# A change to a kernel

A Trainium2 kernel in Tile. Each change is traced through the code before it is run; then its result is given, and at the end why.

## The inputs

The reference program's inputs, by name, type and shape:

~~~text
L0_attn_x: float32 [16, 256, 128]
L0_attn_Wq: float32 [1024, 128]
L0_attn_Wk: float32 [256, 128]
L0_attn_Wv: float32 [256, 128]
L0_attn_Wo: float32 [128, 1024]
L0_attn_qA: float32 [8, 128]
L0_attn_qB: float32 [1024, 8]
L0_attn_kA: float32 [8, 128]
L0_attn_kB: float32 [256, 8]
L0_attn_vA: float32 [8, 128]
L0_attn_vB: float32 [256, 8]
L0_attn_oA: float32 [8, 1024]
L0_attn_oB: float32 [128, 8]
L0_ffn_router_w: float32 [8, 128]
L0_ffn_router_b: float32 [8]
L0_ffn_lang_w: float32 [4, 128]
L0_ffn_lang_b: float32 [4]
L0_ffn_w1: float32 [8, 128, 512]
L0_ffn_b1: float32 [8, 512]
L0_ffn_w2: float32 [8, 512, 128]
L0_ffn_b2: float32 [8, 128]
L1_attn_W_qkv: float32 [128, 384]
L1_attn_b_qkv: float32 [384]
L1_attn_W_out: float32 [128, 128]
L1_attn_b_out: float32 [128]
L1_ffn_gw: float32 [128, 32]
L1_ffn_gb: float32 [32]
L1_ffn_w1: float32 [32, 128, 64]
L1_ffn_b1: float32 [32, 64]
L1_ffn_w3: float32 [32, 128, 64]
L1_ffn_b3: float32 [32, 64]
L1_ffn_w2: float32 [32, 64, 128]
L1_ffn_b2: float32 [32, 128]
L1_ffn_sw1: float32 [128, 128]
L1_ffn_sb1: float32 [128]
L1_ffn_sw3: float32 [128, 128]
L1_ffn_sb3: float32 [128]
L1_ffn_sw2: float32 [128, 128]
L1_ffn_sb2: float32 [128]
~~~

## The kernel

This version passes the check below. Parts that the changes do not touch are left out, as marked.

~~~python
import math
from contextlib import ExitStack
import concourse.bass as bass
import concourse.tile as tile
from concourse import mybir
from concourse.ap import dram_disjoint_views
from concourse._compat import with_exitstack
F32 = mybir.dt.float32
F32R = mybir.dt.float32r
BF16 = mybir.dt.bfloat16
I32 = mybir.dt.int32
U32 = mybir.dt.uint32
AF = mybir.ActivationFunctionType
ALU = mybir.AluOpType
AX = mybir.AxisListType
PSUM = bass.MemoryType.PSUM
DRAM = bass.MemoryType.DRAM
SP = mybir.EngineType.SP
P = 128
NB = 16
NT = 32
T = NT * P
D = 128
EPS = 1e-5
HQ, HKV, HD = 16, 4, 64
E0, K0, F0, SL0 = 8, 2, 512, 256
# ... lines 27 to 30 left out
E1, K1, F1, SL1 = 32, 4, 64, 128
S1 = T * K1 // SL1 + E1
R1 = T + SL1
W1 = 4 * F1 + 1
def bc(ap, shape):
    return ap.to_broadcast(shape)
@with_exitstack
def mk_kernel(ctx, tc, a, out, stop=None):
    nc = tc.nc
    V, A, G, PE = nc.vector, nc.scalar, nc.gpsimd, nc.tensor
    const = ctx.enter_context(tc.tile_pool(name="const", bufs=1))
    ps = ctx.enter_context(tc.tile_pool(name="ps", bufs=2, space=PSUM))
    class _Small:
        pool = None
        def tile(self, *args, **kw):
            return self.pool.tile(*args, **kw)
    small = _Small()
    def small_pool(c, name):
        small.pool = c.enter_context(tc.tile_pool(name=name, bufs=3))
    def bank(tag, shape):
        t = ps.tile([P, 512], F32, tag=tag, name=tag)
        n = 1
        for s in shape:
            n *= s
        v = t[:, :n]
        if len(shape) == 2:
            v = v.rearrange("p (a b) -> p a b", a=shape[0])
        elif len(shape) == 3:
            v = v.rearrange("p (a b c) -> p a b c", a=shape[0], b=shape[1])
        return v
    def load(name, shape, src, eng=None, dt=F32):
        t = const.tile(shape, dt, name=name, tag=name)
        (eng or nc.sync).dma_start(t, src)
        return t
    ident = load("ident", [P, P], a["c_ident"])
    x_sb = const.tile([P, NT, D], F32, name="x_sb")
# ... lines 67 to 69 left out
    upper = const.tile([P, P], BF16, name="upper")
    ones = const.tile([P, P], BF16, name="ones")
    V.memset(ones, 1.0)
    half = const.tile([P, 8], F32, name="half")
# ... lines 74 to 76 left out
    zero = const.tile([P, SL0 // P * D], F32, name="zero")
    V.memset(zero, 0.0)
    def layer_norm(src, tag, pool):
        st = small.tile([P, 2, 6], F32, name="st")
        mv = small.tile([P, 2, 2], F32, name="mv")
        rs = small.tile([P, 2], F32, name="rs")
        h = pool.tile([P, 2, D], F32, name=tag, tag=tag)
        for i in range(2):
            V.bn_stats(st[:, i, :], src[:, i, :])
            V.bn_aggr(mv[:, i, :], st[:, i, :])
        G.tensor_scalar(rs, mv[:, :, 1], EPS, None, ALU.add)
        G.tensor_tensor(rs, rs, half[:, 0:2], ALU.pow)
        for i in range(2):
            V.tensor_scalar(h[:, i, :], src[:, i, :], mv[:, i, 0:1], rs[:, i : i + 1],
                            ALU.subtract, ALU.mult)
        return h
    def transpose2(h, tag):
        pt = bank(tag, [2, P])
        for i in range(2):
            PE.transpose(pt[:, i, :], h[:, i, :], ident)
        return pt
    def split_T(h, pool, tag):
        pt = transpose2(h, "m")
        hi = pool.tile([P, 2, P], F32R, name=tag + "h", tag=tag + "h")
        lo = pool.tile([P, 2, P], F32R, name=tag + "l", tag=tag + "l")
        A.copy(hi, pt)
        V.tensor_tensor(lo, pt, hi.bitcast(F32), ALU.subtract)
        return hi, lo
    def split(pool, w, shape, name):
        hi = pool.tile(shape, F32R, name=name + "_h", tag=name + "_h")
        lo = pool.tile(shape, F32R, name=name + "_l", tag=name + "_l")
        A.copy(hi, w)
        V.tensor_tensor(lo, w, hi.bitcast(F32), ALU.subtract)
        return hi, lo
    def route_common(Ek, Kk, ix, carry, tabs, b, h, views, sfx):
        pos_all, posf_all, ixf_all = tabs
        ixf = ixf_all[:, 2 * b : 2 * b + 2, :]
        V.tensor_copy(ixf, ix[:, :, 0:Kk])
        oh = small.tile([P, 2, Kk, Ek], F32, name="oh" + sfx)
        for i in range(2):
            V.tensor_tensor(oh[:, i], bc(iota[:, None, 0:Ek], [P, Kk, Ek]),
                            bc(ixf[:, i, :, None], [P, Kk, Ek]), ALU.is_equal)
        mk = small.tile([P, 2, Ek], BF16, name="mk" + sfx)
        if Kk == 2:
            V.tensor_tensor(mk, oh[:, :, 0, :], oh[:, :, 1, :], ALU.add)
        else:
            with nc.allow_low_precision("0/1 counts are exact in bfloat16"):
                V.tensor_reduce(mk, oh.rearrange("p i k e -> p i e k"), AX.X, ALU.add)
        rk = bank("m", [3, Ek])
        PE.matmul(rk[:, 0, :], upper, mk[:, 0, :], start=True, stop=True)
        PE.matmul(rk[:, 1, :], upper, mk[:, 1, :], start=True, stop=False)
        PE.matmul(rk[:, 1, :], ones, mk[:, 0, :], start=False, stop=True)
        PE.matmul(rk[:, 2, :], ones, mk[:, 0, :], start=True, stop=False)
        PE.matmul(rk[:, 2, :], ones, mk[:, 1, :], start=False, stop=True)
        pf = small.tile([P, 2, Ek], F32, name="pf" + sfx)
        V.tensor_tensor(pf, rk[:, 0:2, :], bc(carry[:, None, :], [P, 2, Ek]), ALU.add)
        V.tensor_tensor(carry, rk[:, 2, :], carry, ALU.add)
        pm = small.tile([P, 2, Kk, Ek], F32, name="pm" + sfx)
        for i in range(2):
            V.tensor_tensor(pm[:, i], oh[:, i], bc(pf[:, i, None, :], [P, Kk, Ek]), ALU.mult)
        pr = posf_all[:, 2 * b : 2 * b + 2, :]
        V.tensor_reduce(pr, pm, AX.X, ALU.add)
        V.tensor_copy(pos_all[:, 2 * b : 2 * b + 2, :], pr)
        for i in range(2):
            for k in range(Kk):
                n = (2 * b + i) * Kk + k
                G.indirect_dma_start(
                    out=views[n],
                    out_offset=bass.IndirectOffsetOnAxis(
                        ap=pos_all[:, 2 * b + i, k : k + 1], axis=0),
                    in_=h[:, i, :], in_offset=None)
    def slot_table(Ek, Rk, SLk, Sk, carry, basev, views, nv0, sfx):
        sh = int(math.log2(SLk))
        ng = (Sk + P - 1) // P
        cur = small.tile([1, Ek], I32, name="cur" + sfx)
        V.tensor_copy(cur, carry[0:1, :])
        _, tails = nc.values_load_multi_w_load_instructions(
            cur[0:1, :], engines=[SP], min_val=0, max_val=Ek * Rk - SLk,
            skip_runtime_bounds_check_because="counts are at most the token count")
# ... lines 156 to 159 left out
        cnt = small.tile([P, Ek], F32, name="cnt" + sfx)
        V.tensor_tensor(cnt, carry, basev, ALU.subtract)
        V.tensor_scalar(cnt, cnt, float(SLk - 1), None, ALU.add)
        ci = small.tile([P, Ek], I32, name="ci" + sfx)
        V.tensor_copy(ci, cnt)
        V.tensor_scalar(ci, ci, sh, None, ALU.arith_shift_right)
        nt = small.tile([P, Ek], F32, name="nt" + sfx)
        V.tensor_copy(nt, ci)
        cum = small.tile([P, Ek], F32, name="cum" + sfx)
        one = small.tile([P, Ek], F32, name="one" + sfx)
        V.memset(one, 1.0)
        V.tensor_tensor_scan(cum, one, nt, 0.0, ALU.mult, ALU.add)
        dl = small.tile([P, Ek], F32, name="dl" + sfx)
        V.tensor_tensor(dl, cum, nt, ALU.subtract)
        V.scalar_tensor_tensor(dl, dl, float(SLk), basev, ALU.mult, ALU.subtract)
        tab = small.tile([P, ng, 2], F32, name="tab" + sfx)
        cmp = small.tile([P, ng, Ek], F32, name="cmp" + sfx)
        prod = small.tile([P, ng, Ek], F32, name="prod" + sfx)
        ev = small.tile([P, ng], F32, name="ev" + sfx)
        jv = small.tile([P, ng], F32, name="jv" + sfx)
        va = small.tile([P, ng], F32, name="va" + sfx)
# ... lines 181 to 191 left out
        tp = bank("m", [ng, 128])
        for g in range(ng):
            PE.transpose(tp[0:2, g, :], tab[:, g, :], ident)
        ti = small.tile([2, ng * P], I32, name="ti" + sfx)
        V.tensor_copy(ti, tp[0:2].rearrange("p a b -> p (a b)"))
        t1 = small.tile([1, ng * P], I32, name="tr" + sfx)
        nc.sync.dma_start(t1, ti[1:2, :])
        return [ti[0:1, :], t1], dl
    def y_positions(Ek, Kk, tabs, dl, sfx):
        pos_all, posf_all, ixf_all = tabs
        CH = 256 // Ek
        for c in range(NT * Kk // CH):
            sl = lambda t: t.rearrange("p t k -> p (t k)")[:, c * CH : (c + 1) * CH]
            oh = small.tile([P, CH, Ek], F32, name="yo" + sfx)
            V.tensor_tensor(oh, bc(iota[:, None, 0:Ek], [P, CH, Ek]),
                            bc(sl(ixf_all)[:, :, None], [P, CH, Ek]), ALU.is_equal)
            V.tensor_tensor(oh, oh, bc(dl[:, None, :], [P, CH, Ek]), ALU.mult)
            ad = small.tile([P, CH], F32, name="ya" + sfx)
            V.tensor_reduce(ad, oh, AX.X, ALU.add)
            V.tensor_tensor(sl(pos_all), sl(posf_all), ad, ALU.add)
    def slot_regs(rows, s, n, lim):
        vals = []
        for r, t in enumerate(rows):
            _, v = nc.values_load_multi_w_load_instructions(
                t[0:1, s : s + n], engines=[SP], min_val=0, max_val=lim[r],
                skip_runtime_bounds_check_because="slot tables are bounded by construction")
            vals.append(v)
        return vals
    xb0 = nc.dram_tensor("xb0", [E0 * R0 + SL0, D], F32, kind="Internal").ap()
    yb0 = nc.dram_tensor("yb0", [S0 * SL0, D], F32, kind="Internal").ap()
    xv0 = dram_disjoint_views(xb0, NT * K0 + E0 + 1)
    base0 = load("base0", [P, E0], a["c_base0"])
    carry0 = load("carry0", [P, E0], a["c_base0"])
    pos0 = const.tile([P, NT, K0], I32, name="pos0")
    posf0 = const.tile([P, NT, K0], F32, name="posf0")
    ixf0 = const.tile([P, NT, K0], F32, name="ixf0")
    tabs0 = (pos0, posf0, ixf0)
    wgt0 = const.tile([P, NT, K0], F32, name="wgt0")
    nc.sync.dma_start(
        xv0[NT * K0 + E0][E0 * R0 : E0 * R0 + SL0, :].rearrange("(p i) d -> p (i d)", p=P), zero)
    with ExitStack() as c0:
        wp = c0.enter_context(tc.tile_pool(name="w0", bufs=1))
        wqh = wp.tile([P, HQ * HD], F32R, name="wqh")
        wql = wp.tile([P, HQ * HD], F32R, name="wql")
        wkvh = wp.tile([P, 512], F32R, name="wkvh")
        wkvl = wp.tile([P, 512], F32R, name="wkvl")
        wo = wp.tile([P, 8, D], F32, name="wo")
        with tc.tile_pool(name="prep", bufs=1) as pp:
            def lt(name, shape, src):
                t = pp.tile(shape, F32, name=name, tag=name)
                nc.sync.dma_start(t, src)
                return t
# ... lines 244 to 274 left out
        wk = c0.enter_context(tc.tile_pool(name="wk0", bufs=2))
        w3 = c0.enter_context(tc.tile_pool(name="wk03", bufs=3))
        small_pool(c0, "sm0")
        def ld(name, shape, src):
            t = wp.tile(shape, F32, name=name, tag=name)
            nc.sync.dma_start(t, src)
            return t
        cq = ld("cq", [P, 2, HD], a["c_cq"])
        sq = ld("sq", [P, 2, HD], a["c_sq"])
        ck = ld("ck", [P, 2, HD], a["c_ck"])
        sk = ld("sk", [P, 2, HD], a["c_sk"])
        rw = ld("rw", [P, 12], a["rw"])
        rb = ld("rb", [P, 12], a["rb"])
        rdd = [nc.dram_tensor(f"rdd{i}", [4, 256], F32, kind="Internal").ap() for i in range(4)]
        def rope(src, nh, ct, st, i):
            t1 = wk.tile([P, nh, HD], F32, name="t1", tag="t1")
            t2 = wk.tile([P, nh, HD], F32, name="t2", tag="t2")
            q = wk.tile([P, nh, HD], F32, name="qr", tag="qr")
            V.tensor_tensor(t1, src, bc(ct[:, i, None, :], [P, nh, HD]), ALU.mult)
            V.tensor_tensor(t2[:, :, 0:32], src[:, :, 32:64],
                            bc(st[:, i, None, 0:32], [P, nh, 32]), ALU.mult)
            V.tensor_tensor(t2[:, :, 32:64], src[:, :, 0:32],
                            bc(st[:, i, None, 32:64], [P, nh, 32]), ALU.mult)
            G.tensor_tensor(q, t1, t2, ALU.add)
            return q
        def proj(hi, lo, i, wh, wl, c0_, n):
            pq = bank("m", [n])
            cs = slice(c0_, c0_ + n)
            PE.matmul(pq, hi[:, i, :], wh[:, cs], start=True, stop=False)
            PE.matmul(pq, lo[:, i, :], wh[:, cs], start=False, stop=False)
            PE.matmul(pq, hi[:, i, :], wl[:, cs], start=False, stop=True)
            return pq
        def l0_qkv(b):
            h = layer_norm(x_sb[:, 2 * b : 2 * b + 2, :], "h", wk)
            hi, lo = split_T(h, wk, "hT")
            t1all = wk.tile([P, HQ, 256], F32R, name="T1", tag="T1")
            kht = wk.tile([P, HKV, 256], F32R, name="KH", tag="KH")
            klt = wk.tile([P, HKV, 256], F32R, name="KL", tag="KL")
            vt = wk.tile([P, 2, 256], F32, name="VT", tag="VT")
            ks = []
            for i in range(2):
                pk = proj(hi, lo, i, wkvh, wkvl, 0, 512)
                A.copy(vt[:, i, :], pk[:, 256:512])
                k = rope(pk[:, 0:256].rearrange("p (h d) -> p h d", h=HKV), HKV, ck, sk, i)
                kh = wk.tile([P, HKV, 2, HD], F32, name="kh", tag="kh")
                kl = wk.tile([P, HKV, 2, HD], F32, name="kl", tag="kl")
                kb_ = bc(k[:, :, None, :], [P, HKV, 2, HD])
                A.copy(kh.bitcast(F32R), kb_)
                G.tensor_tensor(kl, kb_, kh, ALU.subtract)
                ks.append((kh, kl))
            for src, dst in ((0, kht), (1, klt)):
                for c in range(2):
                    pt = bank("m", [2, 2, P])
                    for hh in range(2):
                        for i in range(2):
                            PE.transpose(pt[:, hh, i, :], ks[i][src][:, 2 * c + hh, :, :]
                                         .rearrange("p a b -> p (a b)"), ident)
                    A.copy(dst[:, 2 * c : 2 * c + 2, :], pt.rearrange("p a b c -> p a (b c)"))
            for c in range(2):
                qs = []
                for i in range(2):
                    pq = proj(hi, lo, i, wqh, wql, c * 512, 512)
                    q = rope(pq.rearrange("p (h d) -> p h d", h=8), 8, cq, sq, i)
                    qsp = wk.tile([P, 8, 2, HD], F32, name="qs", tag=f"qs{i}")
                    A.copy(qsp[:, :, 0, :].bitcast(F32R), q)
                    G.tensor_tensor(qsp[:, :, 1, :], q, qsp[:, :, 0, :], ALU.subtract)
                    qs.append(qsp)
                for d in range(4):
                    pt = bank("m", [2, 2, P])
                    for hh in range(2):
                        for i in range(2):
                            PE.transpose(pt[:, hh, i, :], qs[i][:, 2 * d + hh, :, :]
                                         .rearrange("p a b -> p (a b)"), ident)
                    h0 = 8 * c + 2 * d
                    A.copy(t1all[:, h0 : h0 + 2, :], pt.rearrange("p a b c -> p a (b c)"))
            return t1all, kht, klt, vt
        def l0_heads(b, t1all, kht, klt, vt):
            ao = wk.tile([P, 8, 256], F32, name="ao", tag="ao")
            for g in range(HKV):
                den = small.tile([P, 2, 4], F32, name="den")
                av = bank("av", [2, 256])
                for hh in range(4):
                    h = 4 * g + hh
                    sp = bank("s", [2, 256])
                    for i in range(2):
                        lh = t1all[:, h, i * P : (i + 1) * P]
                        PE.matmul(sp[:, i, :], lh, kht[:, g, :], start=True, stop=False)
                        PE.matmul(sp[:, i, :], lh, klt[:, g, :], start=False, stop=True)
                    nm = small.tile([P, 2], F32, name="nm")
                    V.tensor_reduce(nm, sp, AX.X, ALU.max, negate=True)
                    pr = w3.tile([P, 2, 256], F32, name="pr", tag="pr")
                    for i in range(2):
                        A.activation(pr[:, i, :], sp[:, i, :], AF.Exp, bias=nm[:, i : i + 1],
                                     accum_out=den[:, i, hh : hh + 1])
                    tp = bank("t", [2, 256])
                    for kt in range(2):
                        for i in range(2):
                            PE.transpose(tp[:, kt, i * P : (i + 1) * P],
                                         pr[:, i, kt * P : (kt + 1) * P], ident)
                    pt = w3.tile([P, 2, 256], F32, name="pt", tag="pt")
                    if hh % 2 == 0:
                        V.tensor_copy(pt, tp)
                    else:
                        A.copy(pt, tp)
                    s, j = 64 * (hh % 2), hh // 2
                    for kt in range(2):
                        PE.matmul(av[s : s + 64, j, :], vt[:, kt, g * HD : (g + 1) * HD],
                                  pt[:, kt, :], start=(kt == 0), stop=(kt == 1))
                rd = small.tile([P, 2, 4], F32, name="rd")
                V.reciprocal(rd, den)
                rt = bank("m", [256])
                for i in range(2):
                    PE.transpose(rt[0:4, i * P : (i + 1) * P], rd[:, i, :], ident)
                r4 = small.tile([4, 256], F32, name="r4")
                A.copy(r4, rt[0:4, :])
                dv = rdd[(b * HKV + g) % 4]
                nc.sync.dma_start(dv, r4)
                bcn = w3.tile([P, 2, 256], F32, name="bcn", tag="bcn")
                for s in range(2):
                    nc.sync.dma_start(bcn[64 * s : 64 * s + 64, :, :],
                                      bass.AP(dv.tensor, dv.offset + s * 256,
                                              [[0, 64], [512, 2], [1, 256]]))
                V.tensor_tensor(ao[:, 2 * g : 2 * g + 2, :], av, bcn, ALU.mult)
            return ao
        def l0_out(b, ao):
            po = bank("m", [2, D])
            for i in range(2):
                for j in range(8):
                    PE.matmul(po[:, i, :], ao[:, j, i * P : (i + 1) * P], wo[:, j, :],
                              start=(j == 0), stop=(j == 7))
            xb = x_sb[:, 2 * b : 2 * b + 2, :]
            V.tensor_tensor(xb, po, xb, ALU.add)
        def route0(b):
            h = layer_norm(x_sb[:, 2 * b : 2 * b + 2, :], "h2", w3)
            pt = transpose2(h, "m")
            hT = wk.tile([P, 2, P], F32, name="h2T", tag="h2T")
            A.copy(hT, pt)
            lg = bank("m", [2, 12])
            for i in range(2):
                PE.matmul(lg[:, i, :], hT[:, i, :], rw, start=True, stop=True)
            L = small.tile([P, 2, 12], F32, name="L")
            V.tensor_tensor(L, lg, bc(rb[:, None, :], [P, 2, 12]), ALU.add)
            m4 = small.tile([P, 2], F32, name="m4")
            V.tensor_reduce(m4, L[:, :, 8:12], AX.X, ALU.max, negate=True)
            e4 = small.tile([P, 2, 4], F32, name="e4")
            V.tensor_tensor(e4, L[:, :, 8:12], bc(m4[:, :, None], [P, 2, 4]), ALU.add)
            A.activation(e4, e4, AF.Exp)
            s4 = small.tile([P, 2], F32, name="s4")
            V.tensor_reduce(s4, e4, AX.X, ALU.add)
            V.reciprocal(s4, s4)
            lp5 = small.tile([P, 2, 5], F32, name="lp5")
            V.memset(lp5[:, :, 4:5], 0.0)
            V.tensor_tensor(lp5[:, :, 0:4], e4, bc(s4[:, :, None], [P, 2, 4]), ALU.mult)
            ew = small.tile([P, 2, 4], F32, name="ew")
            V.tensor_tensor(ew, lp5[:, :, 0:4], lp5[:, :, 1:5], ALU.add)
            L2 = small.tile([P, 2, 8], F32, name="L2")
            for q in range(2):
                V.scalar_tensor_tensor(L2[:, :, 4 * q : 4 * q + 4], ew, 0.1,
                                       L[:, :, 4 * q : 4 * q + 4], ALU.mult, ALU.add)
            m8 = small.tile([P, 2], F32, name="m8")
            V.tensor_reduce(m8, L2, AX.X, ALU.max, negate=True)
            e8 = small.tile([P, 2, 8], F32, name="e8")
            V.tensor_tensor(e8, L2, bc(m8[:, :, None], [P, 2, 8]), ALU.add)
            A.activation(e8, e8, AF.Exp)
            s8 = small.tile([P, 2], F32, name="s8")
            V.tensor_reduce(s8, e8, AX.X, ALU.add)
            V.reciprocal(s8, s8)
            V.tensor_tensor(e8, e8, bc(s8[:, :, None], [P, 2, 8]), ALU.mult)
            v8 = small.tile([P, 2, 8], F32, name="v8")
            ix = small.tile([P, 2, 8], U32, name="ix")
            for i in range(2):
                V.max(v8[:, i, :], e8[:, i, :])
                V.max_index(ix[:, i, :], v8[:, i, :], e8[:, i, :])
            sw = small.tile([P, 2], F32, name="sw")
            V.tensor_tensor(sw, v8[:, :, 0], v8[:, :, 1], ALU.add)
            V.reciprocal(sw, sw)
            V.tensor_tensor(wgt0[:, 2 * b : 2 * b + 2, :], v8[:, :, 0:2],
                            bc(sw[:, :, None], [P, 2, 2]), ALU.mult)
            route_common(E0, K0, ix, carry0, tabs0, b, h, xv0, "0")
        nxt = l0_qkv(0)
        for b in range(NB):
            cur = nxt
            if b + 1 < NB:
                nxt = l0_qkv(b + 1)
            ao = l0_heads(b, *cur)
            l0_out(b, ao)
            route0(b)
# ... lines 462 to 464 left out
    with ExitStack() as c0:
# ... lines 466 to 468 left out
        wr = c0.enter_context(tc.tile_pool(name="wr0", bufs=3))
        wk = c0.enter_context(tc.tile_pool(name="f0", bufs=2))
        GRP = 8
        for s in range(S0):
# ... lines 473 to 475 left out
            xg = wr.tile([P, 2, D], F32, name="xg")
            nc.sync.dma_start(xg, xb0[bass.ds(xr[j], SL0), :].rearrange("(p i) d -> p i d", p=P))
            wt = wr.tile([P, W0], F32, name="wt")
# ... lines 479 to 481 left out
            hT = wk.tile([P, 4, 256], F32, name="hTT")
# ... lines 483 to 499 left out
            yg = wr.tile([P, 2, D], F32, name="yg")
# ... lines 501 to 503 left out
    xb1 = nc.dram_tensor("xb1", [E1 * R1 + SL1, D], F32, kind="Internal").ap()
    yb1 = nc.dram_tensor("yb1", [S1 * SL1, D], F32, kind="Internal").ap()
    xv1 = dram_disjoint_views(xb1, NT * K1 + E1 + 1)
    base1 = load("base1", [P, E1], a["c_base1"])
    carry1 = load("carry1", [P, E1], a["c_base1"])
    pos1 = const.tile([P, NT, K1], I32, name="pos1")
    posf1 = const.tile([P, NT, K1], F32, name="posf1")
    ixf1 = const.tile([P, NT, K1], F32, name="ixf1")
    tabs1 = (pos1, posf1, ixf1)
    wgt1 = const.tile([P, NT, K1], F32, name="wgt1")
    const1 = ctx.enter_context(tc.tile_pool(name="const1", bufs=1))
    h4T = const1.tile([P, NB, 2, P], F32, name="h4T")
    nc.sync.dma_start(xv1[NT * K1 + E1][E1 * R1 : E1 * R1 + SL1, :], zero[:, 0:D])
    with ExitStack() as c1:
        wp = c1.enter_context(tc.tile_pool(name="w1", bufs=1))
        wk = c1.enter_context(tc.tile_pool(name="wk1", bufs=2))
        w3 = c1.enter_context(tc.tile_pool(name="wk13", bufs=3))
        small_pool(c1, "sm1")
        def ld(name, shape, src):
            t = wp.tile(shape, F32, name=name, tag=name)
            nc.sync.dma_start(t, src)
            return t
# ... lines 526 to 529 left out
        on1 = wp.tile([1, P], F32R, name="on1")
# ... lines 531 to 535 left out
        NBUF = 2
        QS, KS, VS = [], [], []
        for n in range(NBUF):
            for lst, nm_ in ((QS, "QS"), (KS, "KS"), (VS, "VS")):
                t = wp.tile([P, 2, H1, 32], F32, name=f"{nm_}{n}")
# ... lines 541 to 545 left out
        def stackT(src, tag):
            dst = wk.tile([P, 4, 256], F32R, name=tag, tag=tag)
            for c in range(2):
                pt = bank("m", [2, 2, P])
                for gg in range(2):
                    g = 2 * c + gg
                    for i in range(2):
                        PE.transpose(pt[:, gg, i, :], src[:, i, 4 * g : 4 * g + 4, :]
                                     .rearrange("p a b -> p (a b)"), ident)
                A.copy(dst[:, 2 * c : 2 * c + 2, :], pt.rearrange("p a b c -> p a (b c)"))
            return dst
        def l1_attn(b):
            qs, ks, vs = QS[b % NBUF], KS[b % NBUF], VS[b % NBUF]
            xb = x_sb[:, 2 * b : 2 * b + 2, :]
            for i in range(2):
                for k in range(K0):
                    yk = w3.tile([P, D], F32, name="yk", tag=f"yk{k}")
# ... lines 563 to 568 left out
            h = layer_norm(xb, "h3", wk)
# ... lines 570 to 588 left out
            nm = small.tile([P, 2, H1], F32, name="nm1")
# ... lines 590 to 602 left out
            avs = wk.tile([P, 4, 256], F32, name="avs")
            for g in range(4):
# ... lines 605 to 607 left out
                for j in range(4):
# ... lines 609 to 614 left out
                    pt = w3.tile([P, 2, 256], F32, name="pt1", tag=f"pt{j}")
# ... lines 616 to 623 left out
            o = wk.tile([P, 2, H1, D1], F32, name="o1")
            for i in range(2):
# ... lines 626 to 629 left out
                rd = small.tile([P, H1], F32, name="rd1")
# ... lines 631 to 636 left out
            oT = wk.tile([P, 2, P], F32, name="oT")
            A.copy(oT, pt)
            xo = wk.tile([P, 2, D], F32, name="xo")
# ... lines 640 to 644 left out
        def route1(b):
            h = layer_norm(x_sb[:, 2 * b : 2 * b + 2, :], "h4", w3)
            pt = transpose2(h, "m")
            hT = h4T[:, b]
            A.copy(hT, pt)
            lg = bank("m", [2, E1])
            for i in range(2):
                PE.matmul(lg[:, i, :], hT[:, i, :], gw, start=True, stop=True)
            L = small.tile([P, 2, E1], F32, name="L1")
            V.tensor_tensor(L, lg, bc(gb[:, None, :], [P, 2, E1]), ALU.add)
            m = small.tile([P, 2], F32, name="mm1")
            V.tensor_reduce(m, L, AX.X, ALU.max, negate=True)
            e = small.tile([P, 2, E1], F32, name="e1")
            V.tensor_tensor(e, L, bc(m[:, :, None], [P, 2, E1]), ALU.add)
            A.activation(e, e, AF.Exp)
            s = small.tile([P, 2], F32, name="s1")
            V.tensor_reduce(s, e, AX.X, ALU.add)
            V.reciprocal(s, s)
            sc = small.tile([P, 2, E1], F32, name="sc1")
            V.tensor_tensor(sc, e, bc(s[:, :, None], [P, 2, E1]), ALU.mult)
            s4 = sc.rearrange("p i (g c) -> p (i g) c", c=4)
            pa = small.tile([P, 16, 6], F32, name="pa1")
            V.tensor_tensor(pa[:, :, 0:2], s4[:, :, 0:2], s4[:, :, 2:4], ALU.add)
            V.tensor_tensor(pa[:, :, 2:5], s4[:, :, 0:3], s4[:, :, 1:4], ALU.add)
            V.tensor_tensor(pa[:, :, 5:6], s4[:, :, 0:1], s4[:, :, 3:4], ALU.add)
            gs = small.tile([P, 2, 8], F32, name="gs1")
            V.tensor_reduce(gs.rearrange("p i g -> p (i g)"), pa, AX.X, ALU.max)
            gv = small.tile([P, 2, 8], F32, name="gv1")
            gi = small.tile([P, 2, 8], U32, name="gi1")
            for i in range(2):
                V.max(gv[:, i, :], gs[:, i, :])
                V.max_index(gi[:, i, :], gv[:, i, :], gs[:, i, :])
            gf = small.tile([P, 2, 4], F32, name="gf1")
            V.tensor_copy(gf, gi[:, :, 0:4])
            gk = small.tile([P, 2, 8, 4], F32, name="gk1")
            for i in range(2):
                V.tensor_tensor(gk[:, i], bc(iota[:, 0:8, None], [P, 8, 4]),
                                bc(gf[:, i, None, :], [P, 8, 4]), ALU.is_equal)
            kp = small.tile([P, 2, 8], F32, name="kp1")
            V.tensor_reduce(kp, gk, AX.X, ALU.add)
            V.tensor_scalar(kp, kp, 2.0, -1.0, ALU.mult, ALU.add)
            ms = small.tile([P, 2, E1], F32, name="ms1")
            V.tensor_tensor(ms.rearrange("p i (g c) -> p (i g) c", c=4), s4,
                            bc(kp.rearrange("p i g -> p (i g)")[:, :, None], [P, 16, 4]), ALU.min)
            v8 = small.tile([P, 2, 8], F32, name="v81")
            ix = small.tile([P, 2, 8], U32, name="ix1")
            for i in range(2):
                V.max(v8[:, i, :], ms[:, i, :])
                V.max_index(ix[:, i, :], v8[:, i, :], ms[:, i, :])
            V.tensor_copy(wgt1[:, 2 * b : 2 * b + 2, :], v8[:, :, 0:4])
            route_common(E1, K1, ix, carry1, tabs1, b, h, xv1, "1")
# ... lines 696 to 701 left out
    with ExitStack() as c1:
# ... lines 703 to 705 left out
        wp = c1.enter_context(tc.tile_pool(name="ws", bufs=1))
        wr = c1.enter_context(tc.tile_pool(name="wr1", bufs=4))
        wk = c1.enter_context(tc.tile_pool(name="f1", bufs=3))
        def ld(name, shape, src):
            t = wp.tile(shape, F32, name=name, tag=name)
            nc.sync.dma_start(t, src)
            return t
# ... lines 713 to 718 left out
        NH = 4
        HH = []
        for n in range(NH):
            t = wp.tile([65, P], F32, name=f"HH{n}")
            V.memset(t, 1.0)
            HH.append(t)
        def shared(b):
# ... lines 726 to 729 left out
            s = wk.tile([P, 256], F32, name="ss")
            A.activation(s, pa[:, 0, :], AF.Silu, bias=sb1)
            gt = wk.tile([P, 256], F32, name="sg")
# ... lines 733 to 741 left out
        GRP = 8
        for s in range(S1):
# ... lines 744 to 746 left out
            xg = wr.tile([P, D], F32, name="xg1")
            nc.sync.dma_start(xg, xb1[bass.ds(xr[j], SL1), :])
            wt = wr.tile([P, W1], F32, name="wt1")
# ... lines 750 to 752 left out
            xT = wk.tile([P, P], F32, name="xT1")
# ... lines 754 to 756 left out
            sl = wk.tile([P, P], F32, name="sl")
# ... lines 758 to 763 left out
            yg = wr.tile([P, D], F32, name="yg1")
# ... lines 765 to 767 left out
        for t in range(NT):
            for k in range(K1):
                yk = wr.tile([P, D], F32, name="yk1", tag=f"yk1{k}")
# ... lines 771 to 783 left out
    pq = (np.arange(HQ)[:, None] * HD + perm[None, :]).reshape(-1)
    pk = (np.arange(HKV)[:, None] * HD + perm[None, :]).reshape(-1)
# ... lines 786 to 823 left out
    ct = np.concatenate([cos, cos], 1).reshape(2, P, HD).transpose(1, 0, 2)
    st = np.concatenate([-sin, sin], 1).reshape(2, P, HD).transpose(1, 0, 2)
# ... lines 826 to 837 left out
def kernel(**inputs):
# ... lines 839 to 844 left out
    for n, v in d.items():
        arrays[f"in_{n}_dram"] = v
        aps[n] = nc.dram_tensor(f"in_{n}_dram", v.shape, mybir.dt.from_np(v.dtype),
                                kind="ExternalInput").ap()
    out = nc.dram_tensor("out_0_dram", (T, D), F32, kind="ExternalOutput").ap()
# ... lines 850 to 854 left out
~~~

## The check

Each version is built for the chip and then run in the instruction-level simulator with its race detector on. The run must end, and the outputs must be finite and agree with the reference within bounds. A version can fail by a data race, a semaphore race, a deadlock, NaN or inf, wrong values, a read of memory that it has not written, or a refusal by the build. The simulator fills memory that was never written with NaN and refuses most reads of bytes that still belong to an earlier tile. Tile gives a tile its slot at its first write; tiles of one tag take their slots in the order in which the code first writes them, while other ready work may be reordered; a deadlock over slots is found when the kernel is built.

## Change 1, to the kernel above

~~~diff
--- before.py
+++ after.py
@@ -34,12 +34,25 @@
 W1 = 4 * F1 + 1
 def bc(ap, shape):
     return ap.to_broadcast(shape)
+class Plan:
+    def __init__(self):
+        self.acts = []
+    def at(self, t, fn, *args):
+        self.acts.append((t, len(self.acts), fn, args))
+    def steps(self, t, dt, gen, n):
+        for k in range(n - 1):
+            self.at(t + k * dt, next, gen, None)
+        self.at(t + (n - 1) * dt, lambda: list(gen))
+    def run(self):
+        for _, _, fn, args in sorted(self.acts, key=lambda z: z[:2]):
+            fn(*args)
 @with_exitstack
 def mk_kernel(ctx, tc, a, out, stop=None):
     nc = tc.nc
     V, A, G, PE = nc.vector, nc.scalar, nc.gpsimd, nc.tensor
     const = ctx.enter_context(tc.tile_pool(name="const", bufs=1))
-    ps = ctx.enter_context(tc.tile_pool(name="ps", bufs=2, space=PSUM))
+    ps = ctx.enter_context(tc.tile_pool(name="ps", bufs=6, space=PSUM))
+    psa = ctx.enter_context(tc.tile_pool(name="psa", bufs=2, space=PSUM))
     class _Small:
         pool = None
         def tile(self, *args, **kw):
@@ -48,7 +61,10 @@
     def small_pool(c, name):
         small.pool = c.enter_context(tc.tile_pool(name=name, bufs=3))
     def bank(tag, shape):
-        t = ps.tile([P, 512], F32, tag=tag, name=tag)
+        if tag == "av":
+            t = psa.tile([P, 512], F32, tag="av", name="av")
+        else:
+            t = ps.tile([P, 512], F32, tag="b", name="b")
         n = 1
         for s in shape:
             n *= s
@@ -76,16 +92,18 @@
     V.tensor_copy(upper, load("upf", [P, P], a["c_upper"]))
     zero = const.tile([P, SL0 // P * D], F32, name="zero")
     V.memset(zero, 0.0)
-    def layer_norm(src, tag, pool):
+    def ln_stats(src):
         st = small.tile([P, 2, 6], F32, name="st")
         mv = small.tile([P, 2, 2], F32, name="mv")
         rs = small.tile([P, 2], F32, name="rs")
-        h = pool.tile([P, 2, D], F32, name=tag, tag=tag)
         for i in range(2):
             V.bn_stats(st[:, i, :], src[:, i, :])
             V.bn_aggr(mv[:, i, :], st[:, i, :])
         G.tensor_scalar(rs, mv[:, :, 1], EPS, None, ALU.add)
         G.tensor_tensor(rs, rs, half[:, 0:2], ALU.pow)
+        return mv, rs
+    def ln_apply(src, mv, rs, tag, pool):
+        h = pool.tile([P, 2, D], F32, name=tag, tag=tag)
         for i in range(2):
             V.tensor_scalar(h[:, i, :], src[:, i, :], mv[:, i, 0:1], rs[:, i : i + 1],
                             ALU.subtract, ALU.mult)
@@ -122,12 +140,14 @@
         else:
             with nc.allow_low_precision("0/1 counts are exact in bfloat16"):
                 V.tensor_reduce(mk, oh.rearrange("p i k e -> p i e k"), AX.X, ALU.add)
+        yield
         rk = bank("m", [3, Ek])
         PE.matmul(rk[:, 0, :], upper, mk[:, 0, :], start=True, stop=True)
         PE.matmul(rk[:, 1, :], upper, mk[:, 1, :], start=True, stop=False)
         PE.matmul(rk[:, 1, :], ones, mk[:, 0, :], start=False, stop=True)
         PE.matmul(rk[:, 2, :], ones, mk[:, 0, :], start=True, stop=False)
         PE.matmul(rk[:, 2, :], ones, mk[:, 1, :], start=False, stop=True)
+        yield
         pf = small.tile([P, 2, Ek], F32, name="pf" + sfx)
         V.tensor_tensor(pf, rk[:, 0:2, :], bc(carry[:, None, :], [P, 2, Ek]), ALU.add)
         V.tensor_tensor(carry, rk[:, 2, :], carry, ALU.add)
@@ -139,6 +159,7 @@
         V.tensor_copy(pos_all[:, 2 * b : 2 * b + 2, :], pr)
         for i in range(2):
             for k in range(Kk):
+                yield
                 n = (2 * b + i) * Kk + k
                 G.indirect_dma_start(
                     out=views[n],
@@ -286,17 +307,16 @@
         rw = ld("rw", [P, 12], a["rw"])
         rb = ld("rb", [P, 12], a["rb"])
         rdd = [nc.dram_tensor(f"rdd{i}", [4, 256], F32, kind="Internal").ap() for i in range(4)]
-        def rope(src, nh, ct, st, i):
-            t1 = wk.tile([P, nh, HD], F32, name="t1", tag="t1")
-            t2 = wk.tile([P, nh, HD], F32, name="t2", tag="t2")
-            q = wk.tile([P, nh, HD], F32, name="qr", tag="qr")
+        pl = Plan()
+        def rope(src, nh, ct, st, i, key):
+            t1 = wk.tile([P, nh, HD], F32, name="t1", tag="t1" + key)
+            t2 = wk.tile([P, nh, HD], F32, name="t2", tag="t2" + key)
             V.tensor_tensor(t1, src, bc(ct[:, i, None, :], [P, nh, HD]), ALU.mult)
             V.tensor_tensor(t2[:, :, 0:32], src[:, :, 32:64],
                             bc(st[:, i, None, 0:32], [P, nh, 32]), ALU.mult)
             V.tensor_tensor(t2[:, :, 32:64], src[:, :, 0:32],
                             bc(st[:, i, None, 32:64], [P, nh, 32]), ALU.mult)
-            G.tensor_tensor(q, t1, t2, ALU.add)
-            return q
+            return t1, t2
         def proj(hi, lo, i, wh, wl, c0_, n):
             pq = bank("m", [n])
             cs = slice(c0_, c0_ + n)
@@ -304,87 +324,147 @@
             PE.matmul(pq, lo[:, i, :], wh[:, cs], start=False, stop=False)
             PE.matmul(pq, hi[:, i, :], wl[:, cs], start=False, stop=True)
             return pq
-        def l0_qkv(b):
-            h = layer_norm(x_sb[:, 2 * b : 2 * b + 2, :], "h", wk)
-            hi, lo = split_T(h, wk, "hT")
-            t1all = wk.tile([P, HQ, 256], F32R, name="T1", tag="T1")
-            kht = wk.tile([P, HKV, 256], F32R, name="KH", tag="KH")
-            klt = wk.tile([P, HKV, 256], F32R, name="KL", tag="KL")
-            vt = wk.tile([P, 2, 256], F32, name="VT", tag="VT")
-            ks = []
-            for i in range(2):
-                pk = proj(hi, lo, i, wkvh, wkvl, 0, 512)
-                A.copy(vt[:, i, :], pk[:, 256:512])
-                k = rope(pk[:, 0:256].rearrange("p (h d) -> p h d", h=HKV), HKV, ck, sk, i)
+        def plan_qkv(b):
+            t0 = HQ * b
+            r = {}
+            xb = x_sb[:, 2 * b : 2 * b + 2, :]
+            def stats():
+                r["mv"], r["rs"] = ln_stats(xb)
+            def norm():
+                r["h"] = ln_apply(xb, r["mv"], r["rs"], "h", wk)
+            def tr():
+                r["hi"], r["lo"] = split_T(r["h"], wk, "hT")
+                r["V"] = w3.tile([P, 2, 256], F32, name="VT", tag="VT")
+            pl.at(t0 - 18.6, stats)
+            pl.at(t0 - 17.6, norm)
+            pl.at(t0 - 17.1, tr)
+            def kv(i):
+                pk = proj(r["hi"], r["lo"], i, wkvh, wkvl, 0, 512)
+                A.copy(r["V"][:, i, :], pk[:, 256:512])
+                r["kt", i] = rope(pk[:, 0:256].rearrange("p (h d) -> p h d", h=HKV),
+                                  HKV, ck, sk, i, "k")
+            def kadd(i):
+                t1, t2 = r["kt", i]
+                G.tensor_tensor(t1, t1, t2, ALU.add)
                 kh = wk.tile([P, HKV, 2, HD], F32, name="kh", tag="kh")
+                r["k", 0, i] = kh
+            def khi(i):
+                kb_ = bc(r["kt", i][0][:, :, None, :], [P, HKV, 2, HD])
+                A.copy(r["k", 0, i].bitcast(F32R), kb_)
+            def klo(i):
+                kb_ = bc(r["kt", i][0][:, :, None, :], [P, HKV, 2, HD])
                 kl = wk.tile([P, HKV, 2, HD], F32, name="kl", tag="kl")
-                kb_ = bc(k[:, :, None, :], [P, HKV, 2, HD])
-                A.copy(kh.bitcast(F32R), kb_)
-                G.tensor_tensor(kl, kb_, kh, ALU.subtract)
-                ks.append((kh, kl))
-            for src, dst in ((0, kht), (1, klt)):
-                for c in range(2):
-                    pt = bank("m", [2, 2, P])
-                    for hh in range(2):
-                        for i in range(2):
-                            PE.transpose(pt[:, hh, i, :], ks[i][src][:, 2 * c + hh, :, :]
-                                         .rearrange("p a b -> p (a b)"), ident)
-                    A.copy(dst[:, 2 * c : 2 * c + 2, :], pt.rearrange("p a b c -> p a (b c)"))
-            for c in range(2):
-                qs = []
+                G.tensor_tensor(kl, kb_, r["k", 0, i], ALU.subtract)
+                r["k", 1, i] = kl
+            def ktr(w, c):
+                if c == 0:
+                    nm_ = "KL" if w else "KH"
+                    r[nm_] = wk.tile([P, HKV, 256], F32R, name=nm_, tag=nm_)
+                dst = r["KL"] if w else r["KH"]
+                pt = bank("m", [2, 2, P])
+                for hh in range(2):
+                    for i in range(2):
+                        PE.transpose(pt[:, hh, i, :], r["k", w, i][:, 2 * c + hh, :, :]
+                                     .rearrange("p a b -> p (a b)"), ident)
+                A.copy(dst[:, 2 * c : 2 * c + 2, :], pt.rearrange("p a b c -> p a (b c)"))
+            for i in range(2):
+                t = t0 - 15.6 + i
+                pl.at(t, kv, i)
+                pl.at(t + 0.8, kadd, i)
+                pl.at(t + 1.7, khi, i)
+                pl.at(t + 2.2, klo, i)
+            for n, (w, c) in enumerate(((0, 0), (0, 1), (1, 0), (1, 1))):
+                pl.at(t0 - 11.1 + n, ktr, w, c)
+            def q(c, i):
+                pq = proj(r["hi"], r["lo"], i, wqh, wql, c * 512, 512)
+                r["qt", i] = rope(pq.rearrange("p (h d) -> p h d", h=8), 8, cq, sq, i, f"q{i}")
+                r["q", i] = wk.tile([P, 8, 2, HD], F32, name="qs", tag=f"qs{i}")
+            def qadd(c, i):
+                t1, t2 = r["qt", i]
+                G.tensor_tensor(r["q", i][:, :, 0, :].bitcast(F32R), t1, t2, ALU.add)
+            def qsub(c, i):
+                t1, t2 = r["qt", i]
+                G.tensor_tensor(t1, t1, r["q", i][:, :, 0, :], ALU.subtract)
+            def qlo(c, i):
+                t1, t2 = r["qt", i]
+                G.tensor_tensor(r["q", i][:, :, 1, :], t1, t2, ALU.add)
+            def qtr(c, d):
+                if c == 0 and d == 0:
+                    r["T1"] = wk.tile([P, HQ, 256], F32R, name="T1", tag="T1")
+                pt = bank("m", [2, 2, P])
+                for hh in range(2):
+                    for i in range(2):
+                        PE.transpose(pt[:, hh, i, :], r["q", i][:, 2 * d + hh, :, :]
+                                     .rearrange("p a b -> p (a b)"), ident)
+                h0 = 8 * c + 2 * d
+                A.copy(r["T1"][:, h0 : h0 + 2, :], pt.rearrange("p a b c -> p a (b c)"))
+            for c, tq in ((0, -13.6), (1, -7.6)):
                 for i in range(2):
-                    pq = proj(hi, lo, i, wqh, wql, c * 512, 512)
-                    q = rope(pq.rearrange("p (h d) -> p h d", h=8), 8, cq, sq, i)
-                    qsp = wk.tile([P, 8, 2, HD], F32, name="qs", tag=f"qs{i}")
-                    A.copy(qsp[:, :, 0, :].bitcast(F32R), q)
-                    G.tensor_tensor(qsp[:, :, 1, :], q, qsp[:, :, 0, :], ALU.subtract)
-                    qs.append(qsp)
+                    t = t0 + tq + i
+                    pl.at(t, q, c, i)
+                    pl.at(t + 0.8, qadd, c, i)
+                    pl.at(t + 1.5, qsub, c, i)
+                    pl.at(t + 2.2, qlo, c, i)
                 for d in range(4):
-                    pt = bank("m", [2, 2, P])
-                    for hh in range(2):
-                        for i in range(2):
-                            PE.transpose(pt[:, hh, i, :], qs[i][:, 2 * d + hh, :, :]
-                                         .rearrange("p a b -> p (a b)"), ident)
-                    h0 = 8 * c + 2 * d
-                    A.copy(t1all[:, h0 : h0 + 2, :], pt.rearrange("p a b c -> p a (b c)"))
-            return t1all, kht, klt, vt
-        def l0_heads(b, t1all, kht, klt, vt):
-            ao = wk.tile([P, 8, 256], F32, name="ao", tag="ao")
-            for g in range(HKV):
-                den = small.tile([P, 2, 4], F32, name="den")
-                av = bank("av", [2, 256])
-                for hh in range(4):
-                    h = 4 * g + hh
-                    sp = bank("s", [2, 256])
+                    pl.at(t0 + tq + 4.0 + 0.5 * d, qtr, c, d)
+            return r
+        def plan_heads(b, r):
+            t0 = HQ * b
+            def sc(h):
+                if h == 0:
+                    r["ao"] = wk.tile([P, 8, 256], F32, name="ao", tag="ao")
+                g = h // 4
+                if h % 4 == 0:
+                    r["den", g] = small.tile([P, 2, 4], F32, name="den")
+                sp = bank("s", [2, 256])
+                for i in range(2):
+                    lh = r["T1"][:, h, i * P : (i + 1) * P]
+                    PE.matmul(sp[:, i, :], lh, r["KH"][:, g, :], start=True, stop=False)
+                    PE.matmul(sp[:, i, :], lh, r["KL"][:, g, :], start=False, stop=True)
+                r["s", h] = sp
+            def mx(h):
+                nm = small.tile([P, 2], F32, name="nm")
+                V.tensor_reduce(nm, r["s", h], AX.X, ALU.max, negate=True)
+                r["nm", h] = nm
+            def ex(h):
+                pr = w3.tile([P, 2, 256], F32, name="pr", tag="pr")
+                den = r["den", h // 4]
+                for i in range(2):
+                    A.activation(pr[:, i, :], r["s", h][:, i, :], AF.Exp,
+                                 bias=r["nm", h][:, i : i + 1],
+                                 accum_out=den[:, i, h % 4 : h % 4 + 1])
+                r["p", h] = pr
+            def trp(h):
+                tp = bank("t", [2, 256])
+                for kt in range(2):
                     for i in range(2):
-                        lh = t1all[:, h, i * P : (i + 1) * P]
-                        PE.matmul(sp[:, i, :], lh, kht[:, g, :], start=True, stop=False)
-                        PE.matmul(sp[:, i, :], lh, klt[:, g, :], start=False, stop=True)
-                    nm = small.tile([P, 2], F32, name="nm")
-                    V.tensor_reduce(nm, sp, AX.X, ALU.max, negate=True)
-                    pr = w3.tile([P, 2, 256], F32, name="pr", tag="pr")
-                    for i in range(2):
-                        A.activation(pr[:, i, :], sp[:, i, :], AF.Exp, bias=nm[:, i : i + 1],
-                                     accum_out=den[:, i, hh : hh + 1])
-                    tp = bank("t", [2, 256])
-                    for kt in range(2):
-                        for i in range(2):
-                            PE.transpose(tp[:, kt, i * P : (i + 1) * P],
-                                         pr[:, i, kt * P : (kt + 1) * P], ident)
-                    pt = w3.tile([P, 2, 256], F32, name="pt", tag="pt")
-                    if hh % 2 == 0:
-                        V.tensor_copy(pt, tp)
-                    else:
-                        A.copy(pt, tp)
-                    s, j = 64 * (hh % 2), hh // 2
-                    for kt in range(2):
-                        PE.matmul(av[s : s + 64, j, :], vt[:, kt, g * HD : (g + 1) * HD],
-                                  pt[:, kt, :], start=(kt == 0), stop=(kt == 1))
+                        PE.transpose(tp[:, kt, i * P : (i + 1) * P],
+                                     r["p", h][:, i, kt * P : (kt + 1) * P], ident)
+                r["tp", h] = tp
+            def cp(h):
+                pt = w3.tile([P, 2, 256], F32, name="pt", tag="pt", bufs=4)
+                if h % 2 == 0:
+                    V.tensor_copy(pt, r["tp", h])
+                else:
+                    A.copy(pt, r["tp", h])
+                r["pt", h] = pt
+            def avm(h):
+                g, j = h // 4, (h % 4) // 2
+                if j == 0:
+                    r["av", g] = bank("av", [2, 256])
+                for kt in range(2):
+                    for e in range(2):
+                        PE.matmul(r["av", g][64 * e : 64 * e + 64, j, :],
+                                  r["V"][:, kt, g * HD : (g + 1) * HD],
+                                  r["pt", h - 1 + e][:, kt, :], start=(kt == 0), stop=(kt == 1))
+            def rcp(g):
                 rd = small.tile([P, 2, 4], F32, name="rd")
-                V.reciprocal(rd, den)
+                V.reciprocal(rd, r["den", g])
+                r["rd", g] = rd
+            def rtr(g):
                 rt = bank("m", [256])
                 for i in range(2):
-                    PE.transpose(rt[0:4, i * P : (i + 1) * P], rd[:, i, :], ident)
+                    PE.transpose(rt[0:4, i * P : (i + 1) * P], r["rd", g][:, i, :], ident)
                 r4 = small.tile([4, 256], F32, name="r4")
                 A.copy(r4, rt[0:4, :])
                 dv = rdd[(b * HKV + g) % 4]
@@ -394,21 +474,47 @@
                     nc.sync.dma_start(bcn[64 * s : 64 * s + 64, :, :],
                                       bass.AP(dv.tensor, dv.offset + s * 256,
                                               [[0, 64], [512, 2], [1, 256]]))
-                V.tensor_tensor(ao[:, 2 * g : 2 * g + 2, :], av, bcn, ALU.mult)
-            return ao
-        def l0_out(b, ao):
-            po = bank("m", [2, D])
-            for i in range(2):
+                r["bcn", g] = bcn
+            def nrm(g):
+                V.tensor_tensor(r["ao"][:, 2 * g : 2 * g + 2, :], r["av", g], r["bcn", g],
+                                ALU.mult)
+            for h in range(HQ):
+                n = t0 + h
+                pl.at(n, sc, h)
+                pl.at(n + 0.45, mx, h)
+                pl.at(n + 0.9, ex, h)
+                pl.at(n + 2.2, trp, h)
+                pl.at(n + 2.5, cp, h)
+                if h % 2 == 1:
+                    pl.at(n + 3.7, avm, h)
+            for g in range(HKV):
+                n = t0 + 4 * g + 3
+                pl.at(n + 1.6, rcp, g)
+                pl.at(n + 2.3, rtr, g)
+                pl.at(n + 6.0, nrm, g)
+            def outp(i):
+                if i == 0:
+                    r["po"] = bank("m", [2, D])
                 for j in range(8):
-                    PE.matmul(po[:, i, :], ao[:, j, i * P : (i + 1) * P], wo[:, j, :],
+                    PE.matmul(r["po"][:, i, :], r["ao"][:, j, i * P : (i + 1) * P], wo[:, j, :],
                               start=(j == 0), stop=(j == 7))
+            def res():
+                xb = x_sb[:, 2 * b : 2 * b + 2, :]
+                V.tensor_tensor(xb, r["po"], xb, ALU.add)
+            pl.at(t0 + 21.6, outp, 0)
+            pl.at(t0 + 22.1, outp, 1)
+            pl.at(t0 + 22.6, res)
+            pl.steps(t0 + 23.6, 0.8, route0(b), 12)
+        def route0(b):
             xb = x_sb[:, 2 * b : 2 * b + 2, :]
-            V.tensor_tensor(xb, po, xb, ALU.add)
-        def route0(b):
-            h = layer_norm(x_sb[:, 2 * b : 2 * b + 2, :], "h2", w3)
+            mv, rs = ln_stats(xb)
+            yield
+            h = ln_apply(xb, mv, rs, "h2", w3)
+            yield
             pt = transpose2(h, "m")
             hT = wk.tile([P, 2, P], F32, name="h2T", tag="h2T")
             A.copy(hT, pt)
+            yield
             lg = bank("m", [2, 12])
             for i in range(2):
                 PE.matmul(lg[:, i, :], hT[:, i, :], rw, start=True, stop=True)
@@ -418,7 +524,9 @@
             V.tensor_reduce(m4, L[:, :, 8:12], AX.X, ALU.max, negate=True)
             e4 = small.tile([P, 2, 4], F32, name="e4")
             V.tensor_tensor(e4, L[:, :, 8:12], bc(m4[:, :, None], [P, 2, 4]), ALU.add)
+            yield
             A.activation(e4, e4, AF.Exp)
+            yield
             s4 = small.tile([P, 2], F32, name="s4")
             V.tensor_reduce(s4, e4, AX.X, ALU.add)
             V.reciprocal(s4, s4)
@@ -435,7 +543,9 @@
             V.tensor_reduce(m8, L2, AX.X, ALU.max, negate=True)
             e8 = small.tile([P, 2, 8], F32, name="e8")
             V.tensor_tensor(e8, L2, bc(m8[:, :, None], [P, 2, 8]), ALU.add)
+            yield
             A.activation(e8, e8, AF.Exp)
+            yield
             s8 = small.tile([P, 2], F32, name="s8")
             V.tensor_reduce(s8, e8, AX.X, ALU.add)
             V.reciprocal(s8, s8)
@@ -450,15 +560,11 @@
             V.reciprocal(sw, sw)
             V.tensor_tensor(wgt0[:, 2 * b : 2 * b + 2, :], v8[:, :, 0:2],
                             bc(sw[:, :, None], [P, 2, 2]), ALU.mult)
-            route_common(E0, K0, ix, carry0, tabs0, b, h, xv0, "0")
-        nxt = l0_qkv(0)
+            yield from route_common(E0, K0, ix, carry0, tabs0, b, h, xv0, "0")
         for b in range(NB):
-            cur = nxt
-            if b + 1 < NB:
-                nxt = l0_qkv(b + 1)
-            ao = l0_heads(b, *cur)
-            l0_out(b, ao)
-            route0(b)
+            plan_heads(b, plan_qkv(b))
+        with tc.manual_schedule():
+            pl.run()
         if stop == "a0":
             nc.sync.dma_start(out.rearrange("(t p) d -> p t d", p=P), x_sb)
             return
@@ -566,7 +672,8 @@
                             ap=pos0[:, 2 * b + i, k : k + 1], axis=0))
                     V.scalar_tensor_tensor(xb[:, i, :], yk, wgt0[:, 2 * b + i, k : k + 1],
                                            xb[:, i, :], ALU.mult, ALU.add)
-            h = layer_norm(xb, "h3", wk)
+            mv, rs = ln_stats(xb)
+            h = ln_apply(xb, mv, rs, "h3", wk)
             hi, lo = split_T(h, wk, "hT1")
             for i in range(2):
                 pq = bank("m", [384])
@@ -643,7 +750,9 @@
                 PE.matmul(po[:, i, :], oT[:, i, :], wout, start=True, stop=True)
             V.tensor_tensor(xb, po, xo, ALU.add)
         def route1(b):
-            h = layer_norm(x_sb[:, 2 * b : 2 * b + 2, :], "h4", w3)
+            xb = x_sb[:, 2 * b : 2 * b + 2, :]
+            mv, rs = ln_stats(xb)
+            h = ln_apply(xb, mv, rs, "h4", w3)
             pt = transpose2(h, "m")
             hT = h4T[:, b]
             A.copy(hT, pt)
@@ -692,7 +801,7 @@
                 V.max(v8[:, i, :], ms[:, i, :])
                 V.max_index(ix[:, i, :], v8[:, i, :], ms[:, i, :])
             V.tensor_copy(wgt1[:, 2 * b : 2 * b + 2, :], v8[:, :, 0:4])
-            route_common(E1, K1, ix, carry1, tabs1, b, h, xv1, "1")
+            list(route_common(E1, K1, ix, carry1, tabs1, b, h, xv1, "1"))
         for b in range(NB):
             l1_attn(b)
             route1(b)
~~~

### Trace

1. The diff, in order.
   - `Plan` sorts actions by time, then by insertion.
   - PSUM becomes tag "b" with 6 bufs plus "av" with 2.
   - `layer_norm` splits into `ln_stats` and `ln_apply`.
   - `route_common` and `route0` become generators.
   - `rope` returns `t1, t2` under keyed tags, and "qr" goes.
   - `l0_qkv` becomes `plan_qkv`; VT moves to `w3`; q-hi and q-lo are formed on GpSimd.
   - `l0_heads` and `l0_out` become `plan_heads`; "pt" gets `bufs=4`; `avm` does two heads at once.
   - The block loop becomes `pl.run()` under `tc.manual_schedule()`.
   - Layer 1 calls the split layer norm and `list(route_common(...))`.

2. PSUM banks. A `[P, 512]` F32 tile is 2 KiB, one bank; 6 + 2 = 8, all of PSUM. Before, tags m, s, t and av at 2 bufs each already filled 8, so no fifth tag can exist in the unseen lines. At any point of code order at most 2 + 2 + 2 = 6 non-av tiles were live, so 6 shared "b" slots carry the later phases as well.

3. Generator segments. `route0` yields after stats, apply, transpose, logits, exp, softmax, exp (7). `route_common` then yields after `mk`, after `rk`, and before each of 4 DMAs. Segments 0 to 10 are run by `next(gen, None)`, 11 calls for `n = 12`. The last action, `list(gen)`, runs DMAs 1 to 3. All four scatters are issued. In layer 1 `list(...)` drains 16 of them. No generator is left unrun.

4. Does every action follow its producers? For block b with `t0 = 16b`:
   - stats −18.6, norm −17.6, tr −17.1, kv(0) −15.6, kv(1) −14.6.
   - kadd(1) −13.8, khi(1) −12.9, klo(1) −12.4; ktr at −11.1, −10.1, −9.1, −8.1. Both i are ready before −11.1.
   - q(0,i) −13.6 and −12.6; qlo(0,1) −10.4; qtr(0,d) −9.6 to −8.1. q(1,0) at −7.6 rebinds `r["q", 0]` and `r["qt", 0]` after their last reader at −8.1. qtr(1,3) is at −2.1.
   - sc(0) is at 0, when T1, KH and KL are complete.

5. Heads: sc n, mx n+0.45, ex n+0.9, trp n+2.2, cp n+2.5, avm n+3.7 for odd h. avm(1) at 4.7 needs `r["pt", 0]` (2.5) and `r["pt", 1]` (3.5). For group g: last ex 4g+3.9, rcp 4g+4.6, rtr 4g+5.3, avm(4g+3) 4g+6.7, nrm 4g+9.0. For g = 3, nrm is at 21.0, outp at 21.6 and 22.1, res at 22.6, route from 23.6. For block 15 all of this shifts by 240 without a change of order.

6. Could a slot be needed before its holder's last reader in the plan, which a fixed order can turn into a deadlock? Per tag, first write to last read against the reuse point:
   - VT, 3 bufs: −15.6 to 18.7; reuse at 32.4.
   - T1, 2 bufs: −9.6 to 15; reuse at 22.4.
   - KH: −11.1 to 15; reuse at 20.9. KL: reuse at 22.9.
   - hTh and hTl: −17.1 to −6.6; reuse at 14.9.
   - qs0: −12.8 to −8.1, then −6.8 to −2.1; the next block's first write is at 3.2, when both are free.
   - kh and kl: two per block, done by −8.1; next block from 2.1.
   - t1/t2: each done within 3 units; tags are per i, and the two "k" ones are reused only next block.
   - pr, 3 bufs: n+0.9 to n+2.2; reuse n+3.9. pt, 4 bufs: n+2.5 to at most n+4.7; reuse n+6.5.
   - den, 3 bufs: 4g+0.9 to 4g+4.6; reuse 4g+12.9. av, 2 bufs: 4g+4.7 to 4g+9.0; reuse 4g+12.7.
   - bcn, 3 bufs: 4g+5.3 to 4g+9.0; reuse 4g+17.3. ao: 9.0 to 22.1; reuse 41.
   - h2, 3 bufs: 24.4 to 32.4; reuse 72.4.
   Every reader precedes the reuse in plan order, so no cycle appears.

7. Tag "b" under the plan. Tiles held across actions: s (0.9), tp (0.3), po (1.0), rk (0.8, from t0+30.0). Everything else is written and read inside one action. At most one of each can be live, plus one transient: 5 of 6. If slots go strictly in rotation, the busiest window is po: from 5.6 to 6.6 in the next block's phase come sc(6), trp(6.2), ktr and qtr of the following block (5.9, 6.4): four allocations, short of six. Around s at phase 6 the later ones are trp, qtr at 6.4, and ktr and qtr at 6.9: four again. This holds.

8. `avm` interleaves accumulation groups: kt=0 for e=0 and e=1, then kt=1 for both, all `start=(kt == 0)`. Does the second `start` wipe the first group's bits? The Trainium skill's PSUM page makes a first matmul clear the bank only in the quadrants written. e=0 writes partitions 0–63, e=1 writes 64–127, so the groups are independent. For j=1 the clear hits finished j=0 columns, whose data stay. po's second group starts after its first ended.

9. New operands. `qadd` on GpSimd reads SBUF t1 and t2 and writes SBUF through an F32R view; no PSUM operand reaches GpSimd. q-hi is the rounded sum; q-lo is (t1 − hi) + t2, equal to the old q − hi up to fp32 rounding. `qsub` overwrites t1 after `qadd` read it, and `qlo` follows. Would GpSimd round to F32R like ScalarE did? The Trainium skill does not say; the printed code used VectorE and ScalarE for such outputs, so this is a residual doubt and not a shown fault.

10. Uninitialised reads. The qs halves are both written before qtr. VT halves come from kv(0) and kv(1). den gets all 8 columns from four ex calls. `rt[0:4]` is read only where transposed. `kadd` fills t1 in place before khi.

11. DRAM `rdd[g]` is rewritten 16 units later, after its bcn loads in issue order; Tile tracks the access as dependencies, since only order changed. `carry0` is touched by one route segment per block, blocks in sequence. `x_sb` pairs are per block.

12. SBUF growth: ropes from 12 to 20 KiB, VT +2, pt +2, so about 12 KiB. Layer 0: wk 116, w3 29, w0 about 18, const about 22, small about 7, near 192 KiB against about 208. Part of const is left out, but no printed sum reaches the limit.

13. Left-out callers: parts of `l1_attn`, `shared` and `slot_table` are not shown; printed hunks replace both layer 1 uses of `layer_norm`.

14. Weighing. No deadlock, stale read or bit loss came out of the plan. The riskiest new access is the interleaved `avm` accumulation, closed by `64 * e : 64 * e + 64` selecting disjoint quadrants; next is fixed issue order over shared "b" banks, closed by `bufs=6` against five live. Remaining doubts are the F32R output on GpSimd and the SBUF margin. The forecast is a pass.

Verdict before the run: it passes the check (chance of passing: 79 in 100).

### Result

The version passed the check.

## Why change 1 passed

A near version deadlocked:

~~~text
DeadlockException: Deadlock detected!
Tile VT_860 (needed by I-897, InstTensorCopy from kernel.py::346) is waiting for a slot of tag 'VT' (without tag= or offset=, a tile's tag is its name) of pool 'wk0' (bufs=2); all of that tag's slots are held by VT_201, VT_378.
If the tiles on a line above must be live at the same time, raise bufs= for their tag or give some of them another tag.
  line 957, in kernel: with _tile.TileContext(nc) as tc:
~~~

From that version to this one:

~~~diff
--- before.py
+++ after.py
@@ -335,8 +335,5 @@
             def tr():
                 r["hi"], r["lo"] = split_T(r["h"], wk, "hT")
-                r["T1"] = wk.tile([P, HQ, 256], F32R, name="T1", tag="T1")
-                r["KH"] = wk.tile([P, HKV, 256], F32R, name="KH", tag="KH")
-                r["KL"] = wk.tile([P, HKV, 256], F32R, name="KL", tag="KL")
-                r["V"] = wk.tile([P, 2, 256], F32, name="VT", tag="VT")
+                r["V"] = w3.tile([P, 2, 256], F32, name="VT", tag="VT")
             pl.at(t0 - 18.6, stats)
             pl.at(t0 - 17.6, norm)
@@ -361,5 +358,8 @@
                 r["k", 1, i] = kl
             def ktr(w, c):
-                dst = r["KH"] if w == 0 else r["KL"]
+                if c == 0:
+                    nm_ = "KL" if w else "KH"
+                    r[nm_] = wk.tile([P, HKV, 256], F32R, name=nm_, tag=nm_)
+                dst = r["KL"] if w else r["KH"]
                 pt = bank("m", [2, 2, P])
                 for hh in range(2):
@@ -390,4 +390,6 @@
                 G.tensor_tensor(r["q", i][:, :, 1, :], t1, t2, ALU.add)
             def qtr(c, d):
+                if c == 0 and d == 0:
+                    r["T1"] = wk.tile([P, HQ, 256], F32R, name="T1", tag="T1")
                 pt = bank("m", [2, 2, P])
                 for hh in range(2):
~~~

The lifetime that decides it is that of VT. Its first write is `A.copy(r["V"][:, i, :], pk[:, 256:512])` in `kv(0)` at t0 − 15.6, and its last reader is `avm(15)` at t0 + 18.7. That span of 34.3 exceeds two block periods (32), so three VT tiles are live at once.

With two slots, block 2's first write falls at 16.4 in block 0's time, before `avm(15)`. `cp(15)` at 17.5 takes the branch `A.copy(pt, r["tp", h])`, so under `tc.manual_schedule()` it stands behind the waiting copy on ScalarE, and `avm(15)` needs its result. This cycle is inferred from the code; the message reports only an `InstTensorCopy` for VT_860 waiting on a slot of 'VT' in 'wk0' (bufs=2), held by VT_201 and VT_378, likely blocks 2, 0 and 1.

`w3.tile(..., tag="VT")` gives three slots: reuse moves to 32.4. The T1, KH and KL moves do not alter slot timing, since a slot is taken at first write; with two slots they are reused at 22.4, 20.9 and 22.9, after their last read at 15. In the starting kernel VT also had two slots, but `l0_qkv(b + 2)` came after `l0_heads(b)`, so only two were live.

The trace in hindsight. The forecast was right, and step 6 decided it: VT with "3 bufs: −15.6 to 18.7; reuse at 32.4" recounts correctly, as do its other tag spans.

Step 3 is false where it says "drains 16 of them": `route_common` loops 2 × `Kk` with `K1` = 4, so layer 1 drains 8 scatters. The outcome does not depend on it.

The run settles, for the build and the simulator only, step 9's doubt about an F32R output on GpSimd and step 12's SBUF margin, where part of const was left out. Step 13 rested on left-out callers. The run on a chip is not run.

To carry over. When a loop is rewritten as a fixed-order, time-planned pipeline, compare for each tag the span from first write to last reader in plan order with bufs times the reuse period, since a tile that outlives it can deadlock over slots.
